# A change to a kernel

A Trainium2 kernel in raw Bass. Each change is traced through the code before it is run; then its result is given, and at the end why.

## The inputs

From the reference program:

~~~python
kernel_name = 'mk_macaron_d1_jaxref_r8_eb19ef'
_drawn_inputs = setup_inputs
def setup_inputs(seed: int=0):
    np.random.seed(seed)
    _w = jnp.asarray
    def _L0_attn_setup():
        import jax, jax.numpy as jnp
        import numpy as np
        B, T, C, H = (4, 256, 128, 16)
        D = C // H
        SCALE = float(np.sqrt(C / H))
        key = jax.random.key(seed)
        ks = jax.random.split(key, 6)
        s = 0.02
        return {'X': jax.random.normal(ks[0], (B, T, C), dtype=jnp.float32), 'Wq': jax.random.normal(ks[1], (C, C), dtype=jnp.float32) * s, 'Wk': jax.random.normal(ks[2], (C, C), dtype=jnp.float32) * s, 'Wv': jax.random.normal(ks[3], (C, C), dtype=jnp.float32) * s, 'Wo': jax.random.normal(ks[4], (C, C), dtype=jnp.float32) * s, 'bo': jax.random.normal(ks[5], (C,), dtype=jnp.float32) * s}
    _L0_attn_in = _L0_attn_setup()
    def _L0_ffn_setup():
        import jax, jax.numpy as jnp
        import numpy as np
        BLOCK = 16
        _GRID = jnp.array([0.0, 0.5, 1.0, 1.5, 2.0, 3.0, 4.0, 6.0], dtype=jnp.float32)
        _MID = jnp.array([0.25, 0.75, 1.25, 1.75, 2.5, 3.5, 5.0], dtype=jnp.float32)
        def fp4_quant_dequant(x):
            shape = x.shape
            xb = x.reshape(shape[:-1] + (shape[-1] // BLOCK, BLOCK))
            scale = jnp.max(jnp.abs(xb), axis=-1, keepdims=True) / 6.0
            scale = jnp.maximum(scale, jnp.float32(1e-12))
            xn = xb / scale
            idx = jnp.searchsorted(_MID, jnp.abs(xn))
            q = _GRID[idx] * jnp.sign(xn) * scale
            return q.reshape(shape)
        def fp4_linear(x, w):
            xq = fp4_quant_dequant(x)
            wq = fp4_quant_dequant(w)
            return jnp.einsum('bsk,nk->bsn', xq, wq)
        key = jax.random.key(seed)
        k1, k2, k3, k4 = jax.random.split(key, 4)
        H, I = (128, 352)
        x = jax.random.normal(k1, (4, 512, H), dtype=jnp.float32)
        w_gate = jax.random.normal(k2, (I, H), dtype=jnp.float32) * 0.02
        w_up = jax.random.normal(k3, (I, H), dtype=jnp.float32) * 0.02
        w_down = jax.random.normal(k4, (H, I), dtype=jnp.float32) * 0.02
        return {'x': x, 'w_gate': w_gate, 'w_up': w_up, 'w_down': w_down}
    _L0_ffn_in = _L0_ffn_setup()
    _d = {'L0_attn_X': _L0_attn_in['X'], 'L0_attn_Wq': _L0_attn_in['Wq'], 'L0_attn_Wk': _L0_attn_in['Wk'], 'L0_attn_Wv': _L0_attn_in['Wv'], 'L0_attn_Wo': _L0_attn_in['Wo'], 'L0_attn_bo': _L0_attn_in['bo'], 'L0_ffn_w_gate': _L0_ffn_in['w_gate'], 'L0_ffn_w_up': _L0_ffn_in['w_up'], 'L0_ffn_w_down': _L0_ffn_in['w_down']}
    _x0 = _d['L0_attn_X']
    _d['L0_attn_X'] = jax.random.normal(jax.random.fold_in(jax.random.key(seed), 1), (16, 256, 128), dtype=_x0.dtype)
    del _x0
    return _d
def setup_inputs(seed=0):
    import zlib
    import numpy as np
    out = dict(_drawn_inputs(seed))
    spreads = {}
    factors = {'L0_attn_Wq': 8.0,
     'L0_attn_Wk': 8.0,
     'L0_attn_Wv': 7.223,
     'L0_attn_Wo': 7.073,
     'L0_ffn_w_gate': 5.66,
     'L0_ffn_w_up': 5.501,
     'L0_ffn_w_down': 5.522}
    for name, (base, spread) in spreads.items():
        noise = np.random.default_rng([zlib.crc32(name.encode()), seed]).standard_normal(out[name].shape)
        drawn = base * np.exp(spread * noise) if base else spread * noise
        out[name] = jnp.asarray(drawn.astype(out[name].dtype))
    for name, factor in factors.items():
        out[name] = (out[name] * factor).astype(out[name].dtype)
    return out
~~~

## The kernel

This version passes the check below. Parts that the changes do not touch are left out, as marked.

~~~python
from contextlib import ExitStack
import numpy as np
import concourse.bass as bass
from concourse import mybir
F32 = mybir.dt.float32
BF16 = mybir.dt.bfloat16
I16 = mybir.dt.int16
ALU = mybir.AluOpType
ACT = mybir.ActivationFunctionType
AX_X = mybir.AxisListType.X
P = 128
T = 256
NT = T // P
H = 16
D = 8
# ... lines 16 to 22 left out
PARTS = 3
QROWS = PARTS * PARTS * D
# ... lines 25 to 60 left out
ATT_LAG = {step: lag for lag, steps in enumerate((
    "lnS lnA lnE",
    "lnN bias xT xTc qk c1 split c2",
    "third store stack",
# ... lines 65 to 68 left out
    "oT0 oT1 n0 n1 yT yTc wo wa sS sA sE",
)) for step in steps.split()}
ATT_ORDER = """
ST5 ns1 S0 ST6 AV0 oT0 nm1 n0 ST7 third store lnS S1 S2
ST8 v oT1 n1 lnN ST9 lnA S3 S4 AV1 ST10 S5 yT yTc xT S6
ST11 ns0 oc0 xTc S7 ST0 wo bias S8 ST1 AV2 wa nm0 stack sS S9
ST2 S10 sA lnE ST3 qk sE c1 ST4 split AV3 oc1 c2 S11
""".split()
ATT_UNROLL = 4
PART_TURNS = 2
# ... lines 79 to 89 left out
f.hT0 f.xT lnN f.hT1 f.xq f.gu0 v xT xTc f.lnV f.gu1 qk c1 third f.hq f.h0 f.h1 lnS lnA split lnE f.xr f.lnS f.dn0 f.hr f.lnN f.dn1 c2 store stack
"""
FIRST_SCORES = """
third f.hT0 f.xT lnN f.hT1 f.xq f.gu0 v xT xTc f.gu1 qk c1 f.dn0 f.dn1 f.hq f.h0 f.h1 split f.hr f.xr c2 store stack
# ... lines 94 to 96 left out
REST_SCORES = "S0 S1 S2 lnS S3 f.hT0 S4 lnA S5 f.hT1 S6 lnE S7 f.dn0 S8 ns0 f.dn1 S9 S10 nm0 S11"
FULL = " ".join(ATT_ORDER)
FFN_TO_ATT = [(13, None, FFN_TURN), (14, 0, WARM), (15, 1, WARM), (16, 2, WARM), (17, 3, WARM), (18, 4, FIRST_SCORES),
              (19, None, FIRST_REST), (20, None, REST_TRANSPOSES), (21, 4, REST_SCORES), (None, 1, "bias"), (None, 2, "bias"),
              (None, 3, "bias"), (None, 4, "bias"), (None, 5, FULL), (None, 6, FULL), (None, 7, FULL)]
LAST_PROBS = "ns1 ST5 oT0 n0  ST6 nm1 f.xq  ST7 oT1  ST8  ST9 n1  ST10  ST11 AV0 yT f.xr"
LAST_RESIDUAL = "f.lnN f.xa  ST0  ST1 AV1 oc0 yTc  ST2 AV2  ST3  ST4 AV3 wo f.xq oc1 wa sS sA sE"
# ... lines 104 to 110 left out
FOURTH_PRODUCTS = "f.xr f.h0 sS f.h1 sA sE f.lnN f.xa f.hr f.dn1"
ATT_TO_FFN = [(0, 16, FULL.replace("ST4", "f.lnN f.xa ST4")), (1, 17, FULL.replace("ST4", "f.lnN f.xa ST4")), (None, 18, FULL), (None, 19, FULL),
              (1, 20, LAST_PROBS), (2, 20, LAST_RESIDUAL), (2, 21, LAST_VALUES), (3, 22, SECOND_GATES),
              (4, 22, THIRD_GATES), (None, 21, "sS sA sE"), (4, 22, THIRD_PRODUCTS), (5, 22, FOURTH_GATES), (5, 22, FOURTH_PRODUCTS)]
# ... lines 115 to 148 left out
def first(b, n):
    return isinstance(b, int) and b < n
# ... lines 151 to 166 left out
def wait_apart(eng, semaphore, n, passed):
    eng.wait_ge(semaphore, n)
    if not isinstance(n, int):
        eng.sem_inc(passed, 1)
# ... lines 171 to 185 left out
        for it in its:
# ... lines 187 to 212 left out
        for it in {turn[n] for turn in turns} - {None}:
            for step, lag in pipeline.lag.items():
                assert (pipeline is ffn, it, step) in woven or not 0 <= it - lag < pipeline.batches, (it, step)
def macaron_kernel(nc, X, Wq, Wk, Wv, Wo, bo, Wg, Wu, Wd, out):
    NB, _, C = X.shape
    I = Wg.shape[0]
# ... lines 219 to 222 left out
    N_STORED = 3
    N_LOADED = 3
    assert C == P == H * D and X.shape[1] == T
# ... lines 226 to 228 left out
    with ctx:
        def sb(name, shape, dt=F32, home=ctx):
            return home.enter_context(nc.sbuf_tensor(name, shape, dt))
        def sem(name):
            return ctx.enter_context(nc.semaphore(name))
# ... lines 234 to 238 left out
        ones = sb("ones", [NM_PARTS, T], BF16)
# ... lines 240 to 246 left out
        class QuantBuffers:
            def __init__(self, n, m, turns, home=ctx):
# ... lines 249 to 256 left out
                self.step = sem(f"{n}_step")
                self.magic_ready = sem(f"{n}_magic_ready")
                self.ready = sem(f"{n}_ready")
        class NormBuffers:
            def __init__(self, n, turns, kept=1):
                self.kept = kept
                self.stats, self.mv = sb(f"{n}_stats", [P, NT, 6]), sb(f"{n}_mv", [P, NT, 2])
                self.var_eps, self.rstd = sb(f"{n}_var_eps", [P, NT]), sb(f"{n}_rstd", [P, kept, NT])
                self.mean_neg = sb(f"{n}_mean_neg", [P, NT])
                if turns:
                    self.out = sb(f"{n}_out", [P, turns, NT * C])
                self.shift = sb(f"{n}_shift", [P, kept, NT])
                self.step = sem(f"{n}_step")
                self.rstd_ready = sem(f"{n}_rstd_ready")
                self.mean_neg_ready = sem(f"{n}_mean_neg_ready")
                self.shift_ready = sem(f"{n}_shift_ready")
                self.out_ready = sem(f"{n}_out_ready")
        wn = 3 * KT * P
        weights_only = ExitStack()
        w_raw = sb("w_raw", [P, wn], home=weights_only)
        wn_gu = 2 * KT * P
        wquant = QuantBuffers("w", wn_gu, 1, weights_only)
        dquant = QuantBuffers("wd", wn - wn_gu, 1, weights_only)
        weights_only.close()
        probs = sb("probs", [P, CHUNKS, 512])
        oT = sb("oT", [P, OT_TURNS, PAIRS, T])
        fln = NormBuffers("fln", 2)
        f_sum, f_squares, f_unused = sb("f_sum", [P, NT]), sb("f_squares", [P, NT]), sb("f_unused", [P, 2 * NT, C], BF16)
        xquant = QuantBuffers("xq", NT * C, 2)
        hquant = QuantBuffers("hq", NT * I, 2)
        f_xT = sb("f_xT", [P, 2, T])
        f_silu = sb("f_silu", [P, NT, I])
        f_h = sb("f_h", [P, NT, I])
        f_hT = sb("f_hT", [P, KT, T])
        aln = NormBuffers("aln", 1)
        gln = NormBuffers("gln", 0, NB)
        a_xT = sb("a_xT", [P, XT_TURNS, T])
        qk_rest = sb("qk_rest", [P, 2 * T])
        qk_parts = sb("qk_parts", [P, PART_TURNS, PARTS, 2 * T], BF16)
        q_stack = sb("q_stack", [P, ATT_UNROLL, H, T], BF16)
        k_stack = sb("k_stack", [P, ATT_UNROLL, H, T], BF16)
        v_stack = sb("v_stack", [P, ATT_UNROLL, NT, H * VW])
        nm = sb("nm", [P, NM_BUFFERS, HALVES, NT, NM_PARTS * HH])
        nmT = sb("nmT", [NM_PARTS * HH, HALVES, ATT_UNROLL, T], BF16)
        row_inv = sb("row_inv", [P, NT, H])
        y = sb("y", [P, NT, C])
        yT = sb("yT", [P, T])
        def nm_upper(s, half):
            return nm[:, s % NM_BUFFERS, half].bitcast(BF16).rearrange("p j (w two) -> p j w two", two=2)[:, :, :, 1]
        def v_slots(s, n):
            return v_stack[:, s:s + n].rearrange("p s j (h w) -> p (s j) h w", w=VW)[:, :, :, SLOT:VW]
        v_stack_words = v_stack[:, :, :, :].rearrange("p s j w -> p (s j w)").bitcast(BF16).rearrange("p (n w) -> p n w", w=HG * P)
        q_dram = nc.dram_tensor("q_parts", (ATT_UNROLL, PARTS, D, H, T), BF16, kind="Internal").ap()
        k_dram = nc.dram_tensor("k_parts", (ATT_UNROLL, 2 * PARTS - 1, D, H, T), BF16, kind="Internal").ap()
        banks = [ctx.enter_context(nc.psum_tensor(f"bank{i}", [P, 512], F32)) for i in range(8)]
        s0, s1, s2, st0, st1, ot0, at0, at1 = banks
        att_ps = {"s0": s0, "s1": s1, "s2": s2, "st0": st0, "st1": st1, "ot0": ot0, "at0": at0, "at1": at1}
        def ffn_pipeline(base, steps):
            if base:
                return Pipeline(FFN2_ORDER, FFN2_LAG, FFN_UNROLL, NB, steps)
            return Pipeline(FFN_ORDER, FFN_LAG, FFN_UNROLL, NB, steps, FFN1_END)
        class FfnBanks:
            def __init__(self, gate, up, xT, hT, dn):
                self.gate, self.up, self.xT, self.hT, self.dn = gate, up, xT, hT, dn
        ffn1_ps = FfnBanks(gate=(s0, s2), up=(s1, st0), xT=st1, hT=at0, dn=ot0)
        ffn2_ps = FfnBanks(gate=(s0, at1), up=(s1, s2), xT=at1, hT=st0, dn=st1)
        X_CHUNKS = [(0, 2), (2, 6), (6, NB)]
        x_loaded = [sem(f"x_loaded{i}") for i in range(len(X_CHUNKS))]
        w_cleared, w_loaded, wd_loaded, wa_loaded, bias_loaded = (
            sem("w_cleared"), sem("w_loaded"), sem("wd_loaded"), sem("wa_loaded"), sem("bias_loaded"))
        v_cleared = sem("v_cleared")
        wqk_ready, consts, ones_ready, ones_stacked = sem("wqk_ready"), sem("consts"), sem("ones_ready"), sem("ones_stacked")
        mask_q_ready, mask_k_ready, masks_stacked = sem("mask_q_ready"), sem("mask_k_ready"), sem("masks_stacked")
        wT_filled, wT_read = sem("wT_filled"), sem("wT_read")
        h_half_ready, x_amax_ready = sem("h_half_ready"), sem("x_amax_ready")
        f_sum_ready, f_squares_ready, f_var_ready = sem("f_sum_ready"), sem("f_squares_ready"), sem("f_var_ready")
        f_xT_filled, f_xT_read = sem("f_xT_filled"), sem("f_xT_read")
        gu_filled = [sem(f"gu{j}_filled") for j in range(NT)]
        silu_ready = [sem(f"gu{j}_silu_ready") for j in range(NT)]
        h_ready = [sem(f"gu{j}_h_ready") for j in range(NT)]
        hT_filled = [sem(f"hT{j}_filled") for j in range(NT)]
        hT_read = [sem(f"hT{j}_read") for j in range(NT)]
        dn_filled, x_ready = sem("dn_filled"), sem("x_ready")
        series = sorted({name for name, _, _ in SERIES.values()})
        filled = {k: sem(f"{k}_filled") for k in series}
# ... lines 342 to 348 stand in the diff
        last_step, last_ready, last_filled, last_x = sem("last_step"), sem("last_ready"), sem("last_filled"), sem("last_x")
        LAST = NB - 1
        last_dn = (st1, ot0)
        def halved(base, b):
            return base and isinstance(b, int) and b == LAST
        def alone(b):
            return isinstance(b, int) and b + ALONE >= NB
        passed_act = sem("passed_act")
        passed_sp, passed_pool, passed_dve, passed_pe = sem("passed_sp"), sem("passed_pool"), sem("passed_dve"), sem("passed_pe")
        CONSTS = 8
        block = ctx.enter_context(nc.Block())
        @block.sync
        def _(sp):
            def load_x(n):
                lo, hi = X_CHUNKS[n]
                sp.dma_start(x_all[:, lo:hi], x_dram[:, lo:hi]).then_inc(x_loaded[n], 16)
            load_x(0)
            raw = w_raw[:, :].rearrange("p (t c) -> p t c", c=P)
            for n, w in ((0, Wg), (KT, Wu)):
                sp.dma_start(raw[:, n:n + KT - 1, :], w[0:(KT - 1) * P, :].rearrange("(t p) c -> p t c", p=P)).then_inc(w_loaded, 16)
                sp.dma_start(raw[0:KLAST, n + KT - 1, :], w[(KT - 1) * P:I, :]).then_inc(w_loaded, 16)
            load_x(1)
            sp.dma_start(w_raw[:, wn_gu:wn_gu + I], Wd).then_inc(wd_loaded, 16)
            load_x(2)
            for n, w in enumerate((Wq, Wk, Wv, Wo)):
                sp.dma_start(wqkvo[:, n, :], w).then_inc(wa_loaded, 16)
            for j in range(NT):
                sp.dma_start(bias2[:, j, :], bo.rearrange("(o c) -> o c", o=1).to_broadcast([P, C])).then_inc(bias_loaded, 16)
            words = v_stack_words.shape[2]
            sp.wait_ge(consts, 7)
            sp.dma_start(v_stack_words, zeros_bf[:, 0:HG, :].rearrange("p h k -> p (h k)").unsqueeze(1)
                         .to_broadcast([P, v_stack_words.shape[1], words])).then_inc(v_cleared, 16)
            sp.wait_ge(ones_ready, 1)
            sp.dma_start(k_stack[QROWS:SROWS, :, :, :].rearrange("p s h t -> p (s h) t"),
                         ones[:, :].unsqueeze(1).to_broadcast([NM_PARTS, ATT_UNROLL * H, T])).then_inc(ones_stacked, 16)
            for stack, rows, ready, steps in ((q_stack, mask_q, mask_q_ready, MASK_RUN + 1), (k_stack, mask_k, mask_k_ready, MASK_RUN + 2)):
# ... lines 385 to 397 stand in the diff
                    wait_apart(sp, filled["ST"], CHUNKS * (b - ATT_UNROLL + 1), passed_sp)
                part = D * H * T
                for stack, parts, apart in ((q_stack, q_dram[s], 0), (k_stack, k_dram[s], part)):
                    turns = bass.AP(parts.tensor, parts.offset, [[H * T, PARTS * D], [apart, PARTS], [1, H * T]])
                    sp.dma_start(stack[0:QROWS, s], turns).then_inc(stacks_loaded, 16)
                width = HG * P
                sp.dma_start(q_stack[QROWS:SROWS, s].rearrange("p h t -> p (h t)").rearrange("p (n w) -> p n w", w=width),
                             zeros_bf[0:NM_PARTS].rearrange("p h k -> p (h k)").unsqueeze(1)
                             .to_broadcast([NM_PARTS, H * T // width, width])).then_inc(stacks_loaded, 16)
            def load_nm(half):
                heads = slice(HH * half, HH * half + HH)
                def f(b, s, it):
                    wait_apart(sp, taken["nm"], HALVES * b + half + 1, passed_sp)
                    if not first(b, 1):
# ... lines 412 to 418 stand in the diff
            att.loop(sp)
            att.peeled(range(att.end, att.stop))
            with sp.Fori(0, LAST, 1) as b:
                wait_apart(sp, x_ready, b + NB + 1, passed_sp)
                sp.dma_start(out_dram[:, b, :, :], x_all[:, b, :, :]).then_inc(stored, 16)
            for j in range(NT):
                sp.wait_ge(last_x, j + 1)
                sp.dma_start(out_dram[:, LAST, j, :], x_all[:, LAST, j, :]).then_inc(stored, 16)
            sp.wait_ge(stored, 16 * (LAST + NT))
        @block.gpsimd
        def _(pool):
            nc.gpsimd.memset(ones[:, :], 1.0).then_inc(ones_ready, 1)
            nc.gpsimd.memset(half_power[:, :], -0.5).then_inc(consts, 1)
            nc.gpsimd.memset(minus_one[:, :], -1.0).then_inc(consts, 1)
            nc.gpsimd.memset(ident[:, :], 0.0).then_inc(consts, 1)
            nc.gpsimd.memset(ident_bf[:, :], 0.0).then_inc(consts, 1)
            nc.gpsimd.memset(zeros_bf[:, :, :], 0.0).then_inc(consts, 1)
            pool.wait_ge(consts, 5)
            nc.gpsimd.affine_select(out=ident[:, :], in_=ident[:, :], compare_op=ALU.not_equal, fill=1.0,
                                    base=0, pattern=[[-1, P]], channel_multiplier=1).then_inc(consts, 1)
            nc.gpsimd.affine_select(out=ident_bf[:, :], in_=ident_bf[:, :], compare_op=ALU.not_equal, fill=1.0,
                                    base=0, pattern=[[-1, P]], channel_multiplier=1).then_inc(consts, 1)
            def inverse_std(ln, n):
                pool.wait_ge(ln.step, LNSTEPS * (n + 1))
                nc.gpsimd.tensor_tensor(ln.mean_neg[:, :], ln.mv[:, :, 0], minus_one[:, :], ALU.mult).then_inc(ln.mean_neg_ready, 1)
                at = n
                if ln.kept == 1:
                    at = 0
                    if not first(n, 1):
                        pool.wait_ge(ln.out_ready, NT * n)
                nc.gpsimd.tensor_tensor(ln.rstd[:, at, :], ln.var_eps[:, :], half_power[:, :], ALU.pow).then_inc(ln.rstd_ready, 1)
                pool.wait_ge(ln.rstd_ready, n + 1)
                pool.wait_ge(ln.mean_neg_ready, n + 1)
                nc.gpsimd.tensor_tensor(ln.shift[:, at, :], ln.mean_neg[:, :], ln.rstd[:, at, :], ALU.mult).then_inc(ln.shift_ready, 1)
            def rescale(q, n, s):
                pool.wait_ge(q.step, QSTEPS * (n + 1))
                nc.gpsimd.tensor_tensor(
                    q.out[:, s, :].rearrange("p (n k) -> p n k", k=BLOCK), q.grid[:, s, :].rearrange("p (n k) -> p n k", k=BLOCK),
                    q.scale[:, s, :].unsqueeze(2).to_broadcast([P, q.blocks, BLOCK]), ALU.mult).then_inc(q.ready, 1)
            def rescale_half(j, s, ready):
                n = hquant.blocks // NT
                nc.gpsimd.tensor_tensor(
                    hquant.out[:, s, I * j:I * j + I].rearrange("p (n k) -> p n k", k=BLOCK),
                    hquant.grid[:, s, I * j:I * j + I].rearrange("p (n k) -> p n k", k=BLOCK),
                    hquant.scale[:, s, n * j:n * j + n].unsqueeze(2).to_broadcast([P, n, BLOCK]), ALU.mult).then_inc(ready, 1)
            def ffn(base, ps):
                def x_mean(b, s, it):
                    wait_apart(pool, f_sum_ready, NT * (b + 1), passed_pool)
                    if not first(b, 1):
                        wait_apart(pool, f_squares_ready, NT * b, passed_pool)
                        wait_apart(pool, fln.shift_ready, b, passed_pool)
                    nc.gpsimd.tensor_scalar(fln.mean_neg[:, :], f_sum[:, :], -1.0 / C, None, ALU.mult).then_inc(fln.mean_neg_ready, 1)
                def x_inverse_std(b, s, it):
                    wait_apart(pool, f_squares_ready, NT * (b + 1), passed_pool)
                    nc.gpsimd.tensor_scalar(fln.var_eps[:, :], f_squares[:, :], 1.0 / C, EPS, ALU.mult, ALU.add).then_inc(f_var_ready, 1)
                    pool.wait_ge(f_var_ready, b + 1)
                    if not first(b, 1):
                        pool.wait_ge(fln.out_ready, NT * b)
                    nc.gpsimd.tensor_tensor(fln.rstd[:, 0, :], fln.var_eps[:, :], half_power[:, :], ALU.pow).then_inc(fln.rstd_ready, 1)
                    pool.wait_ge(fln.rstd_ready, b + 1)
                    nc.gpsimd.tensor_tensor(fln.shift[:, 0, :], fln.mean_neg[:, :], fln.rstd[:, 0, :], ALU.mult).then_inc(fln.shift_ready, 1)
                def x_rescale(b, s, it):
                    if base or not first(b, 2):
                        pool.wait_ge(f_xT_filled, b + base - 1)
                    rescale(xquant, b + base, s)
                def h_rescale(b, s, it):
                    if base or not first(b, 2):
                        pool.wait_ge(hT_filled[NT - 1], b + base - 1)
                    if halved(base, b):
                        for j in range(NT):
                            pool.wait_ge(last_step, HALF_STEPS * (j + 1))
                            rescale_half(j, s, last_ready)
                    elif not base:
                        rescale(hquant, b + base, s)
                    else:
                        pool.wait_ge(hquant.step, QSTEPS * (b + base + 1))
                        rescale_half(0, s, h_half_ready)
                        if first(b, WHOLE_BEFORE):
                            rescale_half(1, s, hquant.ready)
                def h_rescale_rest(b, s, it):
                    if halved(base, b) or first(b, WHOLE_BEFORE):
                        return
                    if not (isinstance(b, int) and b >= NB - 2):
                        pool.wait_ge(hquant.step, QSTEPS * (b + base + 1) + QEXPS)
                    rescale_half(1, s, hquant.ready)
                steps = {"xr": x_rescale, "hr": h_rescale}
                if base:
                    steps["hs"] = h_rescale_rest
                else:
                    steps.update({"lnS": x_mean, "lnV": x_inverse_std})
                return ffn_pipeline(base, steps)
            def third_parts(b, s, it):
                pool.wait_ge(parts2_ready, b + 1)
                if first(b, WOVEN_THIRDS):
# ... lines 513 to 518 stand in the diff
            ffn1, ffn2 = ffn(0, ffn1_ps), ffn(NB, ffn2_ps)
            ffn1.peeled([0, 1])
            nc.gpsimd.memset(mask_q[:, :, :], 0.0).then_inc(mask_q_ready, 1)
            nc.gpsimd.memset(mask_k[:, :, :], 0.0).then_inc(mask_k_ready, 1)
            for n in range(MASK_RUN):
                pool.wait_ge(mask_q_ready, n + 1)
                nc.gpsimd.affine_select(out=mask_q[:, :, :], in_=mask_q[:, :, :], compare_op=ALU.not_equal, fill=2.0 ** (MASK_SPLIT - MASK_POWER * n),
                                        base=n, pattern=[[0, NT], [-1, P]], channel_multiplier=MASK_RUN).then_inc(mask_q_ready, 1)
                pool.wait_ge(mask_k_ready, n + 1)
                nc.gpsimd.affine_select(out=mask_k[:, :, :], in_=mask_k[:, :, :], compare_op=ALU.not_equal, fill=-2.0 ** (MASK_POWER * n - MASK_SPLIT - MASK_KEPT),
                                        base=n, pattern=[[0, NT], [-1, P]], channel_multiplier=MASK_RUN).then_inc(mask_k_ready, 1)
            pool.wait_ge(mask_k_ready, MASK_RUN + 1)
            nc.gpsimd.affine_select(out=mask_k[:, :, :], in_=mask_k[:, :, :], compare_op=ALU.is_ge, fill=-2.0 ** (MASK_POWER * MASK_RUN - MASK_SPLIT - MASK_KEPT),
                                    base=MASK_RUN - 1, pattern=[[0, NT], [-1, P]], channel_multiplier=MASK_RUN).then_inc(mask_k_ready, 1)
            ffn1.peeled([2, 3])
            pool.wait_ge(v_cleared, 16)
            nc.gpsimd.memset(v_slots(0, ATT_UNROLL)[:, :, :, D:D + 1], 1.0).then_inc(consts, 1)
            pool.wait_ge(wa_loaded, 16 * 4)
            for n in range(2):
                for half in range(2):
                    nc.gpsimd.tensor_copy(
# ... lines 540 to 546 stand in the diff
            def norm_apply(ln, by, turn, n, b, out_used):
                act.wait_ge(by.shift_ready, (n if by.kept == 1 else b) + 1)
                if out_used:
                    wait_apart(act, *out_used, passed_act)
                at = 0 if by.kept == 1 else b
                for j in range(NT):
                    nc.scalar.activation(ln.out[:, turn, C * j:C * j + C], x_all[:, b, j, :], ACT.Identity,
                                         scale=by.rstd[:, at, j:j + 1], bias=by.shift[:, at, j:j + 1]).then_inc(ln.out_ready, 1)
            def magic(q, n):
                act.wait_ge(q.step, QSTEPS * n + QEXPS)
                nc.scalar.activation(q.magic[:, :], q.exps[:, :], ACT.Copy, scale=MAGIC_MUL, bias=MAGIC_ADD).then_inc(q.magic_ready, 1)
            def ffn(base, ps):
                def magic_weights(b, s, it):
                    if not base and first(b, 1):
                        magic(wquant, 0)
                    elif not base and first(b, 2):
                        magic(dquant, 0)
                def h_magic(b, s, it):
                    if not alone(b):
                        magic(xquant, b + base + ALONE)
                        magic(hquant, b + base)
                def x_sums(b, s, it):
                    if isinstance(b, int):
                        for n, (lo, hi) in enumerate(X_CHUNKS):
                            if lo == b:
                                act.wait_ge(x_loaded[n], 16)
                    if not first(b, 1):
                        wait_apart(act, fln.mean_neg_ready, b, passed_act)
                    for j in range(NT):
                        nc.scalar.activation(f_unused[:, j, :], x_all[:, b, j, :], ACT.Copy, accum_out=f_sum[:, j:j + 1]).then_inc(f_sum_ready, 1)
                def x_squares(b, s, it):
                    wait_apart(act, fln.mean_neg_ready, b + 1, passed_act)
                    if not first(b, 1):
                        wait_apart(act, f_var_ready, b, passed_act)
                    for j in range(NT):
                        nc.scalar.activation(f_unused[:, NT + j, :], x_all[:, b, j, :], ACT.Square, bias=fln.mean_neg[:, j:j + 1],
                                             accum_out=f_squares[:, j:j + 1]).then_inc(f_squares_ready, 1)
                def x_norm(b, s, it):
                    norm_apply(fln, gln if base else fln, s, b + base, b, (xquant.step, QSTEPS * (b + base - 2) + NORMED) if base or not first(b, 2) else None)
                def down(b, s, it):
                    act.wait_ge(dn_filled, b + base + 1)
                    nc.scalar.copy(x_all[:, b, :, :].rearrange("p j c -> p (j c)"), ps.dn[:, 0:NT * C]).then_inc(x_ready, 1)
                def x_copy(b, s, it):
                    if base and copied_by_vector("f.xT", b):
                        return
                    act.wait_ge(f_xT_filled, b + base + 1)
                    if base or not first(b, 2):
                        act.wait_ge(gu_filled[NT - 1], b + base - 1)
                    nc.scalar.copy(f_xT[:, s, :], ps.xT[:, 0:T]).then_inc(f_xT_read, 1)
                def gate_silu(j):
                    def f(b, s, it):
                        act.wait_ge(gu_filled[j], b + base + 1)
                        if base or not first(b, 1):
                            act.wait_ge(h_ready[j], b + base)
                        nc.scalar.activation(f_silu[:, j, :], ps.gate[j][:, 0:I], ACT.Silu).then_inc(silu_ready[j], 1)
                    return f
                def h_copy(j):
                    def f(b, s, it):
                        act.wait_ge(hT_filled[j], b + base + 1)
                        if base or not first(b, 1):
                            act.wait_ge(dn_filled, b + base)
                        cols = slice(P * j, P * j + P)
                        nc.scalar.copy(f_hT[:, 0:KT - 1, cols],
                                       ps.hT[:, 0:(KT - 1) * P].rearrange("p (t c) -> p t c", c=P)).then_inc(hT_read[j], 1)
                        nc.scalar.copy(f_hT[0:KLAST, KT - 1, cols], ps.hT[0:KLAST, (KT - 1) * P:KT * P]).then_inc(hT_read[j], 1)
                    return f
                steps = {"xT": x_copy, "lnN": x_norm, "xq": magic_weights,
                         "hq": h_magic, "dn1": down}
                if not base:
                    steps.update({"lnS": x_sums, "lnV": x_squares})
                for j in range(NT):
                    steps.update({f"gu{j}": gate_silu(j), f"hT{j}": h_copy(j)})
                return ffn_pipeline(base, steps)
            def wait_filled(step, b):
                k, n = count(step, b)
                act.wait_ge(filled[k], n)
                return att_ps[ATT_BANK[step]], taken[k]
            def a_norm(b, s, it):
                norm_apply(aln, aln, 0, b, b, (filled["xT"], b) if not first(b, 1) else None)
            def a_x_copy(b, s, it):
# ... lines 627 to 629 left out
                nc.scalar.copy(a_xT[:, s % XT_TURNS, :], ps[:, 0:T]).then_inc(done, 1)
            def first_parts(b, s, it):
                ps, _ = wait_filled("qk", b)
                if not first(b, PART_TURNS):
                    act.wait_ge(parts_stored, 16 * N_STORED * (b - PART_TURNS + 1))
                nc.scalar.copy(qk_parts[:, s % PART_TURNS, 0, :], ps[:, :]).then_inc(parts1_ready, 1)
            def second_parts(b, s, it):
                act.wait_ge(taken["qk"], b + 1)
                nc.scalar.copy(qk_parts[:, s % PART_TURNS, 1, :], qk_rest[:, :]).then_inc(parts2_ready, 1)
            def v_copy(b, s, it):
# ... lines 640 to 644 left out
                nc.scalar.copy(v_slots(s, 1)[:, :, :, 0:D],
                               ps[:, 0:T].rearrange("p (j h d) -> p j h d", j=NT, d=D)).then_inc(done, 1)
# ... lines 647 to 663 left out
            def o_copy(pair):
                def f(b, s, it):
# ... lines 666 to 670 left out
                    nc.scalar.copy(oT[:, s % OT_TURNS, pair, :], att_ps[AV_BANK][:, 0:T]).then_inc(taken["AV"], 1)
                return f
            def y_copy(b, s, it):
# ... lines 674 to 678 left out
                nc.scalar.copy(yT[:, :], ps[:, 0:T]).then_inc(done, 1)
# ... lines 680 to 703 left out
        def _(dve):
# ... lines 705 to 808 left out
            def ffn(base, ps):
# ... lines 810 to 855 left out
                def x_copy(b, s, it):
                    if base and copied_by_vector("f.xT", b):
                        dve.wait_ge(f_xT_filled, b + base + 1)
                        dve.wait_ge(gu_filled[NT - 1], b + base - 1)
                        nc.vector.tensor_copy(f_xT[:, s, :], ps.xT[:, 0:T]).then_inc(f_xT_read, 1)
# ... lines 861 to 875 left out
            def a_stats(b, s, it):
                dve.wait_ge(x_ready, b + 1)
                norm_stats(aln, b, b)
            def rest(b, s, it):
                dve.wait_ge(parts1_ready, b + 1)
                if not first(b, 1):
                    dve.wait_ge(parts3_ready, b)
                nc.vector.tensor_tensor(qk_rest[:, :], att_ps[ATT_BANK["qk"]][:, :], qk_parts[:, s % PART_TURNS, 0, :],
# ... lines 884 to 911 left out
            def wo_add(b, s, it):
                ps, done = wait_filled("wo", b)
                dve.wait_ge(bias_added, b + 1)
                xb = x_all[:, b, :, :].rearrange("p j c -> p (j c)")
                nc.vector.tensor_tensor(xb, ps[:, 0:NT * C], xb, ALU.add).then_inc(done, 1)
            def o_copy(pair):
                def f(b, s, it):
                    if copied_by_vector(f"oc{pair}", b):
                        dve.wait_ge(filled["AV"], GROUPS * b + 2 * pair + 2)
                        dve.wait_ge(filled["oT"], NT * (b - OT_TURNS + 1))
                        nc.vector.tensor_copy(oT[:, s % OT_TURNS, pair, :], att_ps[AV_BANK][:, 0:T]).then_inc(taken["AV"], 1)
                return f
            def y_copy(b, s, it):
                if copied_by_vector("yTc", b):
                    ps, done = wait_filled("yT", b)
                    dve.wait_ge(filled["wo"], b)
                    nc.vector.tensor_copy(yT[:, :], ps[:, 0:T]).then_inc(done, 1)
            def out_stats(b, s, it):
                wait_apart(dve, taken["wo"], b + 1, passed_dve)
                norm_stats(gln, b, b)
            ffn1, ffn2 = ffn(0, ffn1_ps), ffn(NB, ffn2_ps)
            steps = {"sS": out_stats, "sA": lambda b, s, it: norm_aggregate(gln, b),
                     "sE": lambda b, s, it: norm_variance(gln, b), "lnS": a_stats, "lnA": lambda b, s, it: norm_aggregate(aln, b),
                     "lnE": lambda b, s, it: norm_variance(aln, b), "split": rest, "ns0": split_max(0), "ns1": split_max(1), "wa": wo_add, "yTc": y_copy}
# ... lines 936 to 940 left out
        def _(pe):
# ... lines 942 to 1055 left out
            def a_x_transpose(b, s, it):
                ps, done = bank_for("xT", b, it)
                pe.wait_ge(aln.out_ready, NT * (b + 1))
                for j in range(NT):
                    last = nc.tensor.transpose(ps[:, P * j:P * j + P], aln.out[:, 0, C * j:C * j + C], ident[:, :])
                last.then_inc(done, 1)
            def qk(b, s, it):
# ... lines 1063 to 1066 left out
                for n in range(2):
                    last = nc.tensor.matmul(ps[:, T * n:T * n + T], wqk[:, n].rearrange("c d h -> c (d h)"), a_xT[:, s % XT_TURNS, :], start=True, stop=True)
# ... lines 1069 to 1075 left out
            def scores(c):
                j, h0, n = S_BLOCKS[c]
                keys = P * (j + 1)
                def f(b, s, it):
# ... lines 1080 to 1083 left out
                    if c == 0:
                        pe.wait_ge(stacks_loaded, 16 * N_LOADED * (b + 1))
# ... lines 1086 to 1123 left out
            def attend(g):
# ... lines 1125 to 1129 left out
                def f(b, s, it):
# ... lines 1131 to 1140 left out
                    for h in range(HG):
                        nc.tensor.matmul(ps[VW * h:VW * h + VW, 0:T], window(s, 0, h),
                                         probs[:, slot + h // 2, T * (h % 2):T * (h % 2) + T], start=(half == 0), stop=False,
                                         skip_group_check=True)
                    for h in range(HG):
                        last = nc.tensor.matmul(ps[VW * h:VW * h + VW, P:T], window(s, 1, h),
# ... lines 1147 to 1198 left out
~~~

## The check

Each version is built for the chip and then run in the instruction-level simulator with its race detector on. The run must end, and the outputs must be finite and agree with the reference within bounds. A version can fail by a data race, a semaphore race, a deadlock, NaN or inf, wrong values, a read of memory that it has not written, or a refusal by the build. The simulator fills memory that was never written with NaN and refuses most reads of bytes that still belong to an earlier tile.

## Change 1, to the kernel above

~~~diff
--- before.py
+++ after.py
@@ -342,7 +342,7 @@
         taken = {k: sem(f"{k}_taken") for k in series}
         parts1_ready, parts2_ready, parts3_ready = (
             sem("parts1_ready"), sem("parts2_ready"), sem("parts3_ready"))
-        parts_stored, stacks_loaded, bias_added = sem("parts_stored"), sem("stacks_loaded"), sem("bias_added")
+        stores_seen, parts_stored, stacks_loaded, bias_added = sem("stores_seen"), sem("parts_stored"), sem("stacks_loaded"), sem("bias_added")
         nm_step, inv_ready = sem("nm_step"), sem("inv_ready")
         nm_loaded = [sem(f"nm{n}_loaded") for n in range(HALVES)]
         stored = sem("stored")
@@ -385,13 +385,9 @@
                 sp.wait_ge(ready, steps)
                 sp.dma_start(stack[SROWS:ROWS, :, :, :].rearrange("p s h t -> p (s h) t"),
                              rows[:, :, :].rearrange("r j t -> r (j t)").unsqueeze(1).to_broadcast([MASK_ROWS, ATT_UNROLL * H, T])).then_inc(masks_stacked, 16)
-            def store(b, s, it):
-                wait_apart(sp, parts3_ready, b + 1, passed_sp)
-                for parts, first_part, n, lo in ((q_dram, 0, PARTS, 0), (k_dram, 0, PARTS, T), (k_dram, PARTS, PARTS - 1, T)):
-                    sp.dma_start(parts[s, first_part:first_part + n].rearrange("i d h t -> (d h) i t"),
-                                 qk_parts[:, s % PART_TURNS, 0:n, lo:lo + T]).then_inc(parts_stored, 16)
             def stack(b, s, it):
-                wait_apart(sp, parts_stored, 16 * N_STORED * (b + 1), passed_sp)
+                sp.wait_ge(parts_stored, 16 * N_STORED * (b + 1))
+                sp.sem_inc(stores_seen, 1)
                 if not first(b, 1):
                     wait_apart(sp, stacks_loaded, 16 * N_LOADED * b, passed_sp)
                 if not first(b, ATT_UNROLL):
@@ -412,7 +408,7 @@
                         wait_apart(sp, nm_loaded[half], 16 * b, passed_sp)
                     sp.dma_start(q_stack[QROWS:SROWS, s, heads, :], nmT[:, half, s, :]).then_inc(nm_loaded[half], 16)
                 return f
-            sp_steps = {"store": store, "stack": stack}
+            sp_steps = {"stack": stack}
             sp_steps.update({f"nm{n}": load_nm(n) for n in range(HALVES)})
             att = Pipeline(ATT_ORDER, ATT_LAG, ATT_UNROLL, NB, sp_steps)
             att.peeled(range(att.start))
@@ -513,6 +509,13 @@
                     pool.wait_ge(hquant.step, QSTEPS * (b + BEHIND_EXPS) + QEXPS)
                 nc.gpsimd.tensor_tensor(qk_parts[:, s % PART_TURNS, 2, :], qk_rest[:, :], qk_parts[:, s % PART_TURNS, 1, :],
                                         ALU.subtract).then_inc(parts3_ready, 1)
+            def store(b, s, it):
+                wait_apart(pool, parts3_ready, b + 1, passed_pool)
+                if not first(b, 1):
+                    wait_apart(pool, stores_seen, b, passed_pool)
+                for parts, first_part, n, lo in ((q_dram, 0, PARTS, 0), (k_dram, 0, PARTS, T), (k_dram, PARTS, PARTS - 1, T)):
+                    nc.gpsimd.dma_start(parts[s, first_part:first_part + n].rearrange("i d h t -> (d h) i t"),
+                                 qk_parts[:, s % PART_TURNS, 0:n, lo:lo + T]).then_inc(parts_stored, 16)
             def bias(b, s, it):
                 pool.wait_ge(aln.out_ready, NT * (b + 1))
                 nc.gpsimd.tensor_tensor(x_all[:, b, :, :], x_all[:, b, :, :], bias2[:, :, :], ALU.add).then_inc(bias_added, 1)
@@ -540,7 +543,7 @@
                         wqk[:, n].rearrange("c d (g p i) -> c g p i d", p=2, i=HG)[:, :, half],
                         wqkvo[:, n, :].rearrange("c (g i p d) -> c g p i d", p=2, i=HG, d=D)[:, :, half]).then_inc(wqk_ready, 1)
             pool.wait_ge(bias_loaded, 16 * NT)
-            pool_steps = {"lnE": lambda b, s, it: inverse_std(aln, b), "sE": lambda b, s, it: inverse_std(gln, b), "third": third_parts, "bias": bias}
+            pool_steps = {"lnE": lambda b, s, it: inverse_std(aln, b), "sE": lambda b, s, it: inverse_std(gln, b), "third": third_parts, "store": store, "bias": bias}
             all_phases(pool, ffn1, Pipeline(ATT_ORDER, ATT_LAG, ATT_UNROLL, NB, pool_steps), ffn2, {}, 4)
         @block.scalar
         def _(act):
~~~

### Trace

1. The hunks in order.
 - Semaphores: `stores_seen` is added, one more hardware semaphore.
 - SP: `store` is removed, three DMAs from `qk_parts` to `q_dram`/`k_dram`. In `stack` the wait on `parts_stored` stays, followed by an unconditional `sp.sem_inc(stores_seen, 1)`.
 - `sp_steps` loses `"store"`.
 - Pool: `store` is added with the same three DMAs, waits on `parts3_ready` and `stores_seen`, and increments on `parts_stored`.
 - `pool_steps` gains `"store"`.

2. Legality of the new operands. Source `qk_parts[:, s % PART_TURNS, 0:n, lo:lo + T]` is SBUF bf16 and the destination is DRAM bf16, so there is no cast and no PSUM. The pattern is 128 partitions by 3 (or 2) parts by 256 elements, with runs of 512 bytes. That is 128*3 = 384 runs, or 24 per engine over 16 engines, far from the descriptor limit of a Pool DMA. `s` is a static slot, so no register enters the address. `passed_pool`, `first` and `wait_apart` all exist before use.

3. Does each batch's store run on Pool exactly once? `third store stack` share lag 2. Turn 2 stores batch 0, turn 3 batch 1. Turn 4 stores batch 2 in `FIRST_SCORES`, which contains `store` once, and `REST_SCORES` has none. Turns 5 to 7 use `FULL`, and so do turns 16 and 17, which give batches 14 and 15 of NB = 16. Later turns give batches out of range. The loop of `all_phases` is left out. The step names it weaves already included `store`, and Pool already runs `third` in the same turns.

4. What does the store read, and is it written? `pool.wait_ge(parts2_ready, b + 1)` precedes `third_parts`, whose output raises `parts3_ready`. Pool then waits `parts3_ready >= b+1` before issuing, so part 2 has landed, although Pool instructions in a row order nothing between cores. Part 1 is covered by `parts2_ready`. Part 0 is covered through `parts1_ready`, then DVE's `rest`, then ACT's wait on `taken["qk"]`. All three parts are complete.

5. Can a later batch overwrite `qk_parts` while the DMA reads it? Batch b+2 reuses the slot. ACT's `first_parts` waits `parts_stored >= 48*(b+1)`, which for batch 2 is 48, the whole of store 0. The second part follows `taken["qk"]`, and the third follows `parts2_ready`. The chain still starts at that ACT wait, so both ACT's writes and Pool's write come after the reads.

6. Could `parts_stored` reach a threshold by a mix of batches? Three DMAs each add 16, in pieces, and in-flight DMAs sharing a semaphore may fill each other's count, as the Trainium skill's DMA page warns. Store 0 runs with the count going 0 to 48, and SP's stack 0 waits for 48. Store 1 waits `stores_seen >= 1`, which SP raises only after seeing 48, so its increments lie in 48 to 96. For b = 9, store 9 needs `stores_seen >= 9`. The ninth increment is in stack 8, after 48*9 = 432. When SP waits 48*(b+1), no store past b can have been issued, and the total must be complete. ACT's thresholds are multiples of 48 too, so each is met by whole stores.

7. Is `stores_seen` itself safe? The only incrementer is SP, in order, one per stack, integer batches included because it is not the conditional `passed_sp` form. At Pool's wait for b, stack b cannot have incremented, since it waits for store b, which has not been issued. So b is exactly the largest possible value and one set of increments meets it. For b = 0, `first(b, 1)` skips the wait. With a register `b`, both Pool waits go through `wait_apart`, and on SP the new `sem_inc` separates the neighbouring waits as the old `passed_sp` one did.

8. The removed block also took SP's program order: does store b overwrite DRAM slot `s = b % 4` while stack b-4 still reads it? Formerly SP had issued stack b-1 first, which waits `stacks_loaded >= 48*(b-1)`. Now the release comes from stack b-1's `sem_inc`, which stands before that wait. By then SP has passed stack b-2 with its `stacks_loaded >= 48*(b-2)`, so stacks 0 to b-3 have landed. For b = 4: `stores_seen >= 4` comes from stack 3, after stack 2 waited 96, so stacks 0 and 1 are complete and slot 0 is free. At b = 15, stack 13 waited 624, covering stacks 0 to 12, which includes 11. One turn of margin is lost and one batch remains.

9. The opposite direction: stack b reads `q_dram[s]` after `parts_stored >= 48*(b+1)`, which covers all three writes. Its writes to `q_stack`/`k_stack` keep the `filled["ST"]` wait. Losing SP's own `parts3_ready` wait exposes nothing, because SP touches no `qk_parts` and the store's completion implies it.

10. Can Pool block where it did not before? Store b waits for SP to reach stack b-1, one turn back. SP's earlier obstacles are `nm0`/`nm1` of turns up to that one, `filled["ST"]` of old batches, and its own loads. Those depend on PE, DVE and ACT work of earlier turns, whose Pool contributions were issued earlier in Pool's order. At turn 3 store 1 needs stack 0 of turn 2. At turn 4 store 2 needs stack 1, while `nm0` first appears in turn 4, so no score work is in the way. At turn 5 store 3 needs stack 2, behind turn 4's `nm0`. That needs the scores of batch 0, whose stack depends on store 0. In the woven turns `f.hr` and `f.xr` stand before `store`, so they are not held by it. No cycle appears; the exact `nm` lags are left out, but SP always passed these same waits before its own stores.

11. Other neighbours on Pool: `bias` and `lnE` follow the store and touch other buffers. One extra semaphore leaves the printed list below the 256 on the core, of which some are reserved. SBUF is unchanged.

12. The riskiest new access is the DRAM rewrite of `q_dram[s]`/`k_dram[s]` from another queue. It is closed by `wait_apart(pool, stores_seen, b, passed_pool)` together with stack b-2's `stacks_loaded` wait. The new semaphore also keeps successive stores' increments apart. What remains uncertain is the hidden weaving code; the forecast is a pass.

Verdict before the run: it passes the check (chance of passing: 85 in 100).

### Result

The version passed the check. It also gave the right result on a Trainium2 chip.

## Why change 1 passed

A near version failed with a semaphore race:

~~~text
SemaphoreRace: Pool (I-702) increments semaphore 187:parts_stored from 144 to 160 and is not ordered after SP (I-86)'s wait for it >= 144, which can be met by Pool (I-678) (incremented it to 112), Pool (I-679) (incremented it to 128), Pool (I-680) (incremented it to 144) and also by Pool (I-679) (incremented it to 128), Pool (I-680) (incremented it to 144) and this update: on hardware the wait may pass after either.
~~~

From that version to this one:

~~~diff
--- before.py
+++ after.py
@@ -343,5 +343,5 @@
         parts1_ready, parts2_ready, parts3_ready = (
             sem("parts1_ready"), sem("parts2_ready"), sem("parts3_ready"))
-        parts_stored, stacks_loaded, bias_added = sem("parts_stored"), sem("stacks_loaded"), sem("bias_added")
+        stores_seen, parts_stored, stacks_loaded, bias_added = sem("stores_seen"), sem("parts_stored"), sem("stacks_loaded"), sem("bias_added")
         nm_step, inv_ready = sem("nm_step"), sem("inv_ready")
         nm_loaded = [sem(f"nm{n}_loaded") for n in range(HALVES)]
@@ -387,5 +387,6 @@
                              rows[:, :, :].rearrange("r j t -> r (j t)").unsqueeze(1).to_broadcast([MASK_ROWS, ATT_UNROLL * H, T])).then_inc(masks_stacked, 16)
             def stack(b, s, it):
-                wait_apart(sp, parts_stored, 16 * N_STORED * (b + 1), passed_sp)
+                sp.wait_ge(parts_stored, 16 * N_STORED * (b + 1))
+                sp.sem_inc(stores_seen, 1)
                 if not first(b, 1):
                     wait_apart(sp, stacks_loaded, 16 * N_LOADED * b, passed_sp)
@@ -511,4 +512,6 @@
             def store(b, s, it):
                 wait_apart(pool, parts3_ready, b + 1, passed_pool)
+                if not first(b, 1):
+                    wait_apart(pool, stores_seen, b, passed_pool)
                 for parts, first_part, n, lo in ((q_dram, 0, PARTS, 0), (k_dram, 0, PARTS, T), (k_dram, PARTS, PARTS - 1, T)):
                     nc.gpsimd.dma_start(parts[s, first_part:first_part + n].rearrange("i d h t -> (d h) i t"),
~~~

The risky place is moving the stores to another queue while three DMAs per batch still share `parts_stored`. In the kernel before the change, SP's program order protected the count: stack b waited for `16 * N_STORED * (b + 1)` before SP could issue store b+1.

The near version stores from Pool with only the `parts3_ready` wait. Its message shows SP waiting for 144, that is 48 × 3, for batch 2. I-678, I-679 and I-680 raise the count to 112, 128 and 144. I-702 raises it to 160 and is ordered neither after the wait nor after I-678, so I-679, I-680 and I-702 could meet 144 without I-678. I-702 is likely store 3's first DMA. Stack 2 could then read unfinished parts.

`wait_apart(pool, stores_seen, b, passed_pool)` closes this. SP raises `stores_seen` only after `sp.wait_ge(parts_stored, 16 * N_STORED * (b + 1))`, so store 3 is issued after SP has seen 144. The message states the rule, and the Trainium skill's DMA page agrees that two DMAs in flight on one semaphore can fill each other's count. No chip run of the near version is shown.

Reuse of a DRAM slot also holds: before store b, stack b-2's wait has shown stacks 0 to b-3 landed, which includes b-4.

The trace in hindsight. The forecast was right. Step 6 decided it: 48 before store 1, 432 before store 9, no later store in flight at SP's wait. Step 7 closes the new semaphore, and step 8's 96 and 624 recount correctly.

Step 10 is right where it says "store 3 needs stack 2, behind turn 4's nm0". SP runs plain `ATT_ORDER`, in which `nm0` stands directly before `stack`; stack 2 is therefore behind it on SP. The absence of a cycle holds. Step 11's "`bias` and `lnE` follow the store" holds for `ATT_ORDER` but not everywhere: in the woven line printed just before `FIRST_SCORES`, `lnE` stands before `store`. Its point that they touch other buffers is unaffected.

Steps 3 and 10 rest partly on the left-out weaving code and `nm` lags, step 4 on the left-out end of `rest`, and step 11's semaphore margin on a list not counted. The passing run settles the doubts about a deadlock and about semaphore space for this kernel.

To carry over. When DMAs that share a counting semaphore move from the queue that waits on it to another queue, check what now keeps the next group's increments after that wait or after the increments it counts. Check too that any acknowledgement added comes after the wait or after those increments, and that reuse of the DMA's destination is still ordered.
